# A change to a kernel

A Trainium2 kernel in raw Bass for eight cores. Each change is traced through the code before it is run; then its result is given, and at the end why.

## The inputs

From the reference program:

~~~python
kernel_name = 'mk_decoder_preln_d1_seqx_r4_022de9'
~~~

The reference program's inputs, by name, type and shape, before any split over the cores:

~~~text
x: float32 [4, 512, 1024]
ctx_4096: float32 [4, 64, 1024]
mask_SxS2_bk0: bool [512, 64]
L0_attn_ln_w: float32 [1024]
L0_attn_ln_b: float32 [1024]
L0_attn_Wq: float32 [1024, 1024]
L0_attn_Wk: float32 [256, 1024]
L0_attn_Wv: float32 [256, 1024]
L0_attn_Wo: float32 [1024, 1024]
L0_xattn_w_q: float32 [1024, 1024]
L0_xattn_w_k: float32 [256, 1024]
L0_xattn_w_v: float32 [256, 1024]
L0_xattn_w_out: float32 [1024, 1024]
L0_ffn_route_w: float32 [8, 1024]
L0_ffn_A: float32 [8, 16, 1024]
L0_ffn_Bw: float32 [8, 1024, 16]
~~~

## The kernel

This version passes the check below. Parts that the changes do not touch are left out, as marked.

~~~python
from contextlib import ExitStack
import concourse.bass as bass
from concourse import mybir
F32 = mybir.dt.float32
F16 = mybir.dt.float16
BF16 = mybir.dt.bfloat16
I32 = mybir.dt.int32
U8 = mybir.dt.uint8
ACT = mybir.ActivationFunctionType
ALU = mybir.AluOpType
AX = mybir.AxisListType
CORES = 8
P = 128
B, S, D = 4, 512, 1024
HALVES = CORES // B
SQ = S // HALVES
C = 64
H, G, DH = 32, 8, 32
R = H // G
E, LR = 8, 16
NT = S // P
QT = SQ // P
KC = D // P
KV = G * DH
# ... lines 25 to 32 left out
PAIRS = R // 2
HP = H // 2
PER_G = PAIRS * NT
STEPS = HP * NT
LATE = KC * D // 2
class Chain:
    def __init__(self, eng, sem):
        self.eng, self.sem, self.n = eng, sem, 0
    def link(self, ins):
        self.n += 1
        ins.then_inc(self.sem, 1)
        self.eng.wait_ge(self.sem, self.n)
# ... lines 45 to 49 left out
def rsqrt(eng, ch, out, v, tmp, iters=3):
# ... lines 51 to 67 left out
def norm_factors(dve, ch, norm, t):
    own = slice(t, t + 1)
    v, r = norm["va"][:, own], norm["rs"][:, own]
    tmp = norm["tmp"][:, own]
    ch.link(dve.tensor_scalar(v, norm["mv"][:, t, 1:2], EPS, None, ALU.add))
# ... lines 73 to 77 left out
    ch.link(dve.tensor_scalar(v, norm["mv"][:, t, 0:1], -1.0, None, ALU.mult))
    return dve.tensor_tensor(v, v, r, ALU.mult)
def normalise(act, z, norm, xt, t):
    return act.activation(z[:, t, :], xt[:, t, :], ACT.Identity, scale=norm["rs"][:, t:t + 1], bias=norm["va"][:, t:t + 1])
def ring_wait(eng, sem, use, ring):
    if use >= ring:
# ... lines 84 to 94 stand in the diff
    ch.link(dve.tensor_scalar(mean, total, 1.0 / size, None, ALU.mult))
    ch.link(dve.tensor_scalar(steps, pos, mean, None, ALU.mult))
    ch.link(dve.tensor_scalar(steps.bitcast(I32), steps.bitcast(I32), EXPONENT, None, ALU.bitwise_and))
    return dve.tensor_scalar(steps, steps, 1.5, None, ALU.mult)
def round_row(eng, row, step):
    return eng.tensor_scalar(row, row, step, step, ALU.add, ALU.subtract)
# ... lines 101 to 103 left out
def rows_of_wo(keep):
    places = [keep["Wo"]] + keep["late"]
    rows = [p[:].bitcast(F32).rearrange("p (j n) -> p j n", n=D) for p in places]
    return [r[:, j, :] for r in rows for j in range(r.shape[1])]
def project(nc, a, keep):
    ctx = ExitStack()
    with ctx:
        def sb(name, shape, dt):
            return ctx.enter_context(nc.sbuf_tensor("p_" + name, shape, dt))
        def sem(name):
            return ctx.enter_context(nc.semaphore("p_" + name))
        xt, wm, wr, cst, headsK, headsQ, Vs, id16 = (keep[n] for n in ("xt", "wm", "wr", "cst", "headsK", "headsQ", "Vs", "id16"))
        id32, wsum_o, pos_o = keep["id32"], keep["wsum_o"], keep["pos_o"]
        nat_o = rows_of_wo(keep)
        raw_k = sb("raw_k", [P, KC, KV], F32)
        raw_v = sb("raw_v", [P, KC, KV], F32)
# ... lines 120 to 126 stand in the diff
        ones = keep["ones"]
        magic = sb("magic", [P, 1], F32)
        junk = sb("junk", [P, 2, D], BF16)
        wsum = sb("wsum", [P, 2], F32)
        wpart = sb("wpart", [P, KC // 2], F32)
# ... lines 132 to 147 stand in the diff
        sq = sb("sq", [P, NT], F32)
# ... lines 149 to 151 left out
        psA = ctx.enter_context(nc.psum_tensor("p_psA", [P, 4, S], F32))
        psT = [ctx.enter_context(nc.psum_tensor(f"p_psT{i}", [P, S], F32)) for i in range(2)]
        psX = ctx.enter_context(nc.psum_tensor("p_psX", [P, S], F32))
        psW = ctx.enter_context(nc.psum_tensor("p_psW", [P, 5], F32))
        lnw_rows = psA[:, 0:2].rearrange("p a n -> p (a n)")
        lnb_rows = psA[:, 2:4].rearrange("p a n -> p (a n)")
        psQ = [psT[0][:], psT[1][:], psX[:], psA[:, 0]]
        GUESS_K, TOTAL_V, TOTAL_K, TOTAL_Q, GUESS_O = range(5)
        x_in = [sem(f"x_in{t}") for t in range(NT)]
        ident_in, ln_in, angles_in, pos_k_in, pos_o_in = sem("ident_in"), sem("ln_in"), sem("angles_in"), sem("pos_k_in"), sem("pos_o_in")
# ... lines 162 to 168 stand in the diff
        q_full = sem("q_full")
        guessed_k, guessed_o, nat_k_round = sem("guessed_k"), sem("guessed_o"), sem("nat_k_round")
        summed_k, summed_v, summed_q = sem("summed_k"), sem("summed_v"), sem("summed_q")
        totalled, total_read = sem("totalled"), sem("total_read")
# ... lines 173 to 176 left out
        limited = [sem(f"limited{n}") for n in range(3)]
        limited_act, limited_dve = sem("limited_act"), sem("limited_dve")
        cos_k, turned_k, k_hi, k_lo = sem("cos_k"), sem("turned_k"), sem("k_hi"), sem("k_lo")
# ... lines 180 to 191 stand in the diff
        def unit_in(u):
            n, kp = divmod(u, KP)
# ... lines 194 to 199 left out
        def own_heads(i):
# ... lines 201 to 207 stand in the diff
            return own[:, :, DH:2 * DH], turn_c[:, buf, at].rearrange("p (h d) -> p h d", d=DH), own[:, :, 0:DH]
# ... lines 209 to 216 stand in the diff
            sp.dma_start(raw_v[:], a["wvT"].rearrange("p (k n) -> p k n", k=KC)).then_inc(raw_v_in, 16)
            sp.dma_start(raw_k[:], a["wkT"].rearrange("p (k n) -> p k n", k=KC)).then_inc(raw_k_in, 16)
            for k in range(KC):
                sp.dma_start(raw_q[:, k, :], a["wqT"][:, k * D:(k + 1) * D]).then_inc(raw_q_in[k], 16)
            nat = a["wo_nat"].rearrange("(p j) n -> p j n", p=P)
            for j in range(ROWS_O):
                sp.dma_start(nat_o[j], nat[:, j, :]).then_inc(nat_o_in[j], 16)
        @block.tensor
        def _(pe):
            def total(use, chunks):
                if use == TOTAL_V:
                    pe.wait_ge(total_read, 1)
                elif use >= TOTAL_K:
                    pe.wait_ge(scaled[(WV, WK, WQ)[use - TOTAL_K]], 1)
                for i, src in enumerate(chunks):
                    mm = pe.matmul(psW[:, use:use + 1], ones[:], src, start=(i == 0), stop=(i == len(chunks) - 1))
                mm.then_inc(totalled, 1)
            def transpose_act(t):
                pe.wait_ge(q_magic, t + 1)
                for n in range(2):
                    ring_wait(pe, t_free, 2 * t + n, 2)
                    for j in range(KP):
# ... lines 239 to 271 stand in the diff
                    pe.wait_ge(limited_act, LIMITED_ON_ACT.index(u) + 1)
                elif u in LIMITED_ON_DVE:
                    pe.wait_ge(limited_dve, LIMITED_ON_DVE.index(u) + 1)
                else:
# ... lines 276 to 291 stand in the diff
                for n in range(2):
                    act.wait_ge(t_full, 2 * t + n + 1)
                    act.activation(aT[:, KP * n:KP * n + KP, t * P:(t + 1) * P], psT[n][:].rearrange("p (k q) -> p k q", k=KP),
                                   ACT.Copy, bias=-MAGIC).then_inc(t_free, 1)
# ... lines 296 to 298 left out
            def limit_unit(u):
                act.wait_ge(clipped[WQ], u + 1)
                act.activation(unit_out(u), unit_in(u), ACT.Copy, bias=-MAGIC).then_inc(limited_act, 1)
            def values_high(t):
                act.wait_ge(kv_full, t + 1)
                act.activation(Vs[:, t, :, 0:DH], psA[:, t, KV:2 * KV].rearrange("p (g d) -> p g d", g=G), ACT.Copy,
                               scale=sx[:, t:t + 1]).then_inc(v_hi, 1)
# ... lines 306 to 310 left out
            def queries_high(i):
# ... lines 312 to 315 left out
                buf, at = turn_half(i)
# ... lines 317 to 321 left out
            def sum_wq(i):
                for k in (2 * i, 2 * i + 1):
                    act.wait_ge(raw_q_in[k], 16)
                if i >= 1:
                    act.wait_ge(summed_q, i)
# ... lines 327 to 338 stand in the diff
            add_pair(raw_v[:], wsum[:, 0:1]).then_inc(summed_v, 1)
# ... lines 340 to 368 stand in the diff
                pool.wait_ge(tok_scale, t // 2 + 1)
                pool.tensor_scalar(y[t], y[t], sq[:, t:t + 1], MAGIC, ALU.mult, ALU.add).then_inc(q_magic, 1)
            def divide(n, w):
                pool.wait_ge(scaled[n], 1)
                pool.tensor_scalar(w, w, wr[:, n:n + 1], MAGIC, ALU.mult, ALU.add).then_inc(rounded[n], 1)
# ... lines 374 to 379 left out
            def limit_unit(u):
                pool.wait_ge(clipped[WQ], u + 1)
                pool.tensor_scalar(unit_out(u), unit_in(u), 1.0, -MAGIC, ALU.mult, ALU.add).then_inc(limited[WQ], 1)
            def turn_keys(t):
                pool.wait_ge(cos_k, t + 1)
                own = slice(t * KV, (t + 1) * KV)
                pool.tensor_tensor(turn_c[:, 0, own], turn_c[:, 0, own], turn_s[:, 0, own], ALU.add).then_inc(turned_k, 1)
            def keys_low():
                pool.wait_ge(k_hi, 1)
                k_ = headsK.rearrange("p t g c -> p (t g) c")
                pool.tensor_tensor(k_[:, :, 2 * DH:], turn_c[:, 0].rearrange("p (h d) -> p h d", d=DH), k_[:, :, 0:DH],
                                   ALU.subtract).then_inc(k_lo, 1)
# ... lines 392 to 398 stand in the diff
                pool.tensor_tensor(lower, whole, upper, ALU.subtract)
            pool.wait_ge(raw_v_in, 16)
            divide(WV, raw_v[:])
# ... lines 402 to 406 left out
            limit(WK, raw_k[:], Wt[:, :, 0:KV])
            to_integers(2)
            to_integers(3)
# ... lines 410 to 422 stand in the diff
            for i in range(HALF_TURNS):
# ... lines 424 to 430 left out
        def _(dve):
# ... lines 432 to 435 left out
            dve.wait_ge(ident_in, 16)
            ch.link(dve.tensor_copy(id16[:], id32[:]))
            def stats(t):
                dve.wait_ge(x_in[t], 16)
                tile_stats(dve, ch, mv[:, t, :], bn[:, t, :], xt[:, t, :], held[:, 0:1])
# ... lines 441 to 447 stand in the diff
                for _ in range(3):
# ... lines 449 to 458 left out
            def largest(t):
                add_bias(t)
                ins = dve.tensor_reduce(am[:, t:t + 1], y[t], AX.X, ALU.max, apply_absolute_value=True)
                if t % 2 == 1:
                    ch.link(ins)
# ... lines 464 to 468 left out
            def scale_of(n, use, size):
                dve.wait_ge(totalled, use + 1)
                ch.link(dve.tensor_scalar(wm[:, n:n + 1], psW[:, use:use + 1], 1.0 / size, EPS, ALU.mult, ALU.max))
                dve.reciprocal(wr[:, n:n + 1], wm[:, n:n + 1]).then_inc(scaled[n], 1)
            def clip(n, w):
                return dve.tensor_scalar(w, w, MAGIC + 1, MAGIC - 1, ALU.min, ALU.max).then_inc(clipped[n], 1)
            def clip_unit(u):
# ... lines 476 to 480 left out
                if u in LIMITED_ON_DVE:
                    dve.wait_ge(clipped[WQ], u + 1)
                    dve.tensor_scalar(unit_out(u), unit_in(u), MAGIC, None, ALU.subtract).then_inc(limited_dve, 1)
# ... lines 484 to 490 stand in the diff
            def turn_keys(t):
                dve.wait_ge(v_hi, t + 1)
                turn(psA[:, t, 0:KV], KV, sx_k[:, t:t + 1], t, 0, t * KV).then_inc(cos_k, 1)
                dve.scalar_tensor_tensor(Vs[:, t, :, DH + 1:], psA[:, t, KV:2 * KV].rearrange("p (g d) -> p g d", g=G),
                                         sx[:, t:t + 1], Vs[:, t, :, 0:DH], ALU.mult, ALU.subtract).then_inc(kv_free, 1)
            stats(0)
# ... lines 497 to 505 stand in the diff
            dve.wait_ge(total_read, GUESS_K + 1)
            ch.link(dve.tensor_scalar(step_k[:], pos_k[:], guess[:], None, ALU.mult))
            ch.link(dve.tensor_scalar(step_k[:].bitcast(I32), step_k[:].bitcast(I32), EXPONENT, None, ALU.bitwise_and))
# ... lines 509 to 526 stand in the diff
            ch.link(dve.tensor_scalar(sx_k[:], sx[:], wm[:, WK:WK + 1], 1.0 / SHRINK, ALU.mult, ALU.mult))
            dve.wait_ge(angles_in, 32)
            scale_of(WQ, TOTAL_Q, D * D)
            dve.wait_ge(scaled[WQ], 1)
# ... lines 531 to 551 stand in the diff
                    lower, whole, upper = query_parts(i)
                    dve.tensor_tensor(lower, whole, upper, ALU.subtract)
EARLY = PER_G + 6
# ... lines 555 to 557 left out
def rows_at(step):
    def before(step):
        return min(FIRST + 2 * step, EARLY + step, STEPS)
# ... lines 561 to 567 stand in the diff
NE = E * LR
# ... lines 569 to 575 stand in the diff
def dve_chunks(h):
    return 2 if h % 2 == 1 and h < HP * KC // (2 * KC - 2) or h in (HP - 4, HP - 3, HP - 1) else 1
def attend(nc, a, keep, parts):
    ctx = ExitStack()
    with ctx:
        def sb(name, shape, dt):
            return ctx.enter_context(nc.sbuf_tensor("a_" + name, shape, dt))
        def pb(name, shape, dt=F32):
            return ctx.enter_context(nc.psum_tensor("a_" + name, shape, dt))
        def sem(name):
            return ctx.enter_context(nc.semaphore("a_" + name))
        xt, Wo, wr, cst, headsK, headsQ, Vs, id16 = (keep[n] for n in ("xt", "Wo", "wr", "cst", "headsK", "headsQ", "Vs", "id16"))
        kB, vB, ctx_kv = keep["kB"], keep["vB"], keep["ctx_kv"]
        whole, z, norm, mb = (keep[n] for n in ("whole", "z", "norm", "mb"))
        wm, wsum_o, nat_o, nat_o_in = keep["wm"], keep["wsum_o"], rows_of_wo(keep), keep["nat_o_in"]
        step_o = keep["step_o"]
        junk = sb("junk", [P, 2, D], BF16)
# ... lines 593 to 597 left out
        st = sb("st", [P, ST_RING, 1 + PAIRS, S], F16)
# ... lines 599 to 601 left out
        nm = sb("nm", [P, 2, NT, PAIRS], F16)
# ... lines 603 to 612 left out
        psT = pb("psT", [P, 2 * S], F16)
        psM = [pb(f"psM{i}", [P, S]) for i in range(2)]
        psS = [pb(f"psS{i}", [P, S]) for i in range(2)]
        psC = pb("psC", [P, S])
        psO = [pb(f"psO{i}", [P, S]) for i in range(2)]
        first_banks = psM + psO + psS
        wo_sum = psC[:, 2 * C + KV:2 * C + KV + 1]
        O = [bank[:, 0:NT * (DH + 1)].rearrange("p (t c) -> p t c", t=NT) for bank in psO]
        fixed = sem("fixed")
        raw_in = [sem(f"raw_in{i}") for i in range(RAW_RING)]
        scaled, clipped, split_hi = sem("scaled"), sem("clipped"), sem("split_hi")
        done = [sem(f"done{i}") for i in range(RAW_RING)]
        wo_total, nat_o_round, summed_o, wo_scaled = (sem(n) for n in ("wo_total", "nat_o_round", "summed_o", "wo_scaled"))
        ctx_in, whole_in, ctx_full = sem("ctx_in"), sem("whole_in"), sem("ctx_full")
        t_full, t_free = sem("t_full"), sem("t_free")
# ... lines 628 to 634 stand in the diff
        o_scale, o_magic, o_int = sem("o_scale"), sem("o_magic"), sem("o_int")
# ... lines 636 to 642 stand in the diff
        t_order += [("out", t) for t in range(QT)]
        assert len(t_order) == T_USES
        t_place = {use: i for i, use in enumerate(t_order)}
# ... lines 646 to 688 left out
        def _(pe):
            def t_bank(*use):
                ring_wait(pe, t_free, t_place[use], 1)
                return psT
            def stack(g, n):
                bank = t_bank("stack", g, n)
# ... lines 695 to 697 left out
                for i in range(2):
                    for t in range(QT):
                        at = (S if n == 0 else 0) + i * SQ + t * P
                        mm = pe.transpose(bank[0:96, at:at + P], headsQ[:, t, R * g + 2 * n + i, :], id16[:])
                mm.then_inc(t_full, 1)
            def rows(w):
                g, pr, t = w // PER_G, w // NT % PAIRS, w % NT
                pe.wait_ge(t_free, t_place["stack", g, pr] + 1)
                bank, ring = bank_of(w)
                ring_wait(pe, m_free, w, ring)
                pe.matmul(bank[:], st[0:96, g % ST_RING, 1 + pr, t * P:(t + 1) * P], st[0:96, g % ST_RING, 0, :],
                          start=True, stop=True).then_inc(m_full, 1)
# ... lines 710 to 732 stand in the diff
                pe.matmul(psS[step % 2][:], st[0:97, g % ST_RING, 0, c * P:(c + 1) * P], st[0:97, g % ST_RING, 1 + pr, :],
                          start=True, stop=True).then_inc(s_full, 1)
            def weigh(h, t):
# ... lines 736 to 741 left out
                bank = O[h % 2]
# ... lines 743 to 748 left out
            def project_context(step):
# ... lines 750 to 754 left out
                for i, k in (divmod(n, KC) for n in share):
                    if i < 2:
                        mm = pe.matmul(psC[:, i * C:(i + 1) * C], wk[:, k, i * P:(i + 1) * P], cf[:, k, 0, :], start=(k == 0), stop=(k == KC - 1))
                    else:
                        mm = pe.matmul(psC[:, 2 * C:2 * C + KV], cf[:, k].rearrange("p a c -> p (a c)"), wv[:, k, :],
                                       start=(k == 0), stop=(k == KC - 1))
# ... lines 761 to 772 stand in the diff
            for step in range(STEPS):
                g, i = divmod(step, PER_G)
# ... lines 775 to 781 left out
                if i == MAX_AT and g + 1 < G:
                    max_rows(g + 1)
                if i in STACK_AT and g + 3 < G:
                    stack(g + 3, STACK_AT[i])
# ... lines 786 to 792 stand in the diff
                if CTX_AT <= step < CTX_AT + CTX_STEPS:
                    project_context(step)
# ... lines 795 to 801 stand in the diff
                for k in range(KC):
                    mm = pe.transpose(bank[:, k * P:(k + 1) * P], qi[:, t, k * P:(k + 1) * P], id16[:])
                mm.then_inc(t_full, 1)
            transpose_out(0)
            for t in range(QT):
                pe.wait_ge(t_free, t_place["out", t] + 1)
                for n in range(2):
                    use = STEPS + 2 * t + n
                    ring_wait(pe, m_free, use, 2)
                    for k in range(KC):
                        mm = pe.matmul(psM[use % 2][:], oT[:, t, k, :], Wo[:, k * D + n * S:k * D + (n + 1) * S], start=(k == 0), stop=(k == KC - 1))
# ... lines 813 to 819 stand in the diff
                act.wait_ge(t_full, t_place["stack", g, n] + 1)
                first, num = ((0, 2), (2, 1))[n]
                act.activation(st[0:96, g % ST_RING, first:first + num, :].rearrange("p a q -> p (a q)"), psT[0:96, 0:num * S],
# ... lines 823 to 834 stand in the diff
                    act.wait_ge(pv_done, h - 2)
                act.wait_ge(s_full, step + 1)
                act.activation(pt[:, h % 3, c, :], psS[step % 2][:], ACT.Exp).then_inc(s_free, 1)
            def split_high(i):
                n, at, cols = pieces[i]
# ... lines 840 to 848 stand in the diff
                wait_piece(act, i)
                if i == rounds[0]:
                    act.wait_ge(wo_scaled, 1)
                act.activation(w, w, ACT.Identity, scale=wr[:, WO:WO + 1], bias=magic[:]).then_inc(scaled, 1)
# ... lines 853 to 863 stand in the diff
                if step > 0:
                    exps(step)
                if step < 2:
                    lay_stack(2, step)
                if i == MAX_AT and g + 1 < G:
# ... lines 869 to 876 stand in the diff
                    else:
                        scale_piece(i)
            act.wait_ge(o_scale, 1)
            act.activation(y[:, 1, :], att[:, 1, :], ACT.Identity, scale=osq[:, 1:2], bias=magic[:]).then_inc(o_magic, 1)
            for t in range(QT):
                act.wait_ge(t_full, t_place["out", t] + 1)
# ... lines 883 to 910 left out
        def _(dve):
# ... lines 912 to 929 left out
            def split_low(i):
                n, at, cols = pieces[i]
                dve.wait_ge(split_hi, splits.index(i) + 1)
                dve.scalar_tensor_tensor(parts[n][1][:, at:at + cols], raw[:, i % RAW_RING, 0:cols], UP, parts[n][0][:, at:at + cols],
                                         ALU.mult, ALU.subtract).then_inc(done[i % RAW_RING], 1)
            def clip_piece(i):
                w = raw[:, i % RAW_RING, :]
                dve.wait_ge(scaled, rounds.index(i) + 1)
                dve.tensor_scalar(w, w, MAGIC + 1, MAGIC - 1, ALU.min, ALU.max).then_inc(clipped, 1)
# ... lines 939 to 946 stand in the diff
                maxima(w)
            dve.wait_ge(mask_in, 16)
            dve.tensor_scalar(mb[:], mk[:], -MASKED, MASKED, ALU.mult, ALU.add)
            for step in range(STEPS):
# ... lines 951 to 954 left out
                if h >= 1 and c < dve_chunks(h - 1):
# ... lines 956 to 963 stand in the diff
                    dve.tensor_scalar(cst[:, 3:4], wm[:, WO:WO + 1], 1.0 / QB, None, ALU.mult)
# ... lines 965 to 1001 left out
            ch.link(dve.tensor_scalar(va, norm["mv"][:, :, 1], EPS, None, ALU.add))
            rsqrt(dve, ch, rs, va, norm["tmp"][:])
            ch.link(dve.tensor_scalar(va, norm["mv"][:, :, 0], -1.0, None, ALU.mult))
# ... lines 1005 to 1009 left out
NH = 2 * R
# ... lines 1011 to 1014 left out
def finish(nc, a, keep, parts, out):
    ctx = ExitStack()
    with ctx:
        def sb(name, shape, dt):
            return ctx.enter_context(nc.sbuf_tensor("b_" + name, shape, dt))
        def pb(name, shape, dt=F32):
            return ctx.enter_context(nc.psum_tensor("b_" + name, shape, dt))
        def sem(name):
            return ctx.enter_context(nc.semaphore("b_" + name))
# ... lines 1024 to 1046 left out
        xt = keep["xt"]
# ... lines 1048 to 1066 left out
        psX = [pb(f"psX{i}", [P, S]) for i in range(2)]
        psQ = [pb(f"psQ{i}", [P, S]) for i in range(2)]
        psW = [pb(f"psW{i}", [P, S]) for i in range(2)]
        psC = pb("psC", [P, NH, C])
        psV = pb("psV", [P, S])
        O = psV[:, 0:4 * 2 * (DH + 1)].rearrange("p (a h c) -> p a h c", a=4, h=2)
        fixed = sem("fixed")
# ... lines 1074 to 1115 left out
        def _(pe):
# ... lines 1117 to 1153 left out
            def scores(u):
                t, gp = divmod(u, GP)
                if t == 0:
                    pe.wait_ge(q_free, gp + 1)
                if u == 0:
                    pe.wait_ge(fixed, 1)
                    pe.wait_ge(ctx_lo, 1)
                ring_wait(pe, c_free, u, 1)
                pe.matmul(psC[:], idb[:], bc(mb[:, t, :], 1, NH), start=True, stop=False)
                for i in range(2):
                    g = 2 * gp + i
                    q = [p[:, g, t * P:(t + 1) * P] for p in qT]
                    mm = products(psC[:, R * i:R * i + R, :], three(q, [p[:, g] for p in kB]), first=False, last=(i == 1))
                mm.then_inc(c_full, 1)
# ... lines 1168 to 1202 left out
            def expert_rows(t):
                pe.wait_ge(x_free, x_place["ln3", t, 1] + 1)
                bank = q_bank(q_exp(t))
# ... lines 1206 to 1209 left out
            def transpose_wh(t):
                pe.wait_ge(wh_ready, t + 1)
                bank = x_bank("wh", t, 0)
                pe.transpose(bank[:, 0:P], wh[:, t].rearrange("p e r -> p (e r)"), idf[:]).then_inc(x_full, 1)
            def expert_out(t, n):
                pe.wait_ge(x_free, x_place["wh", t, 0] + 1)
# ... lines 1216 to 1222 stand in the diff
            for gp in range(2):
# ... lines 1224 to 1332 left out
            def stats(t):
                tile_stats(dve, ch, norm["mv"][:, t, :], norm["bn"][:, t, :], xt[:, t, :], held[:])
# ... lines 1335 to 1421 left out
def build(nc, a, out):
    ctx = ExitStack()
    with ctx:
        def sb(name, shape, dt):
            return ctx.enter_context(nc.sbuf_tensor(name, shape, dt))
# ... lines 1427 to 1429 left out
        keep = {
            "xt": sb("xt", [P, NT, D], F32),
# ... lines 1432 to 1435 left out
            "id16": sb("id16", [P, P], F16),
            "id32": sb("id32", [P, P], F32),
            "ones": sb("ones", [P, P], F32),
            "late": [sb(f"wq_late_{p}", [P, LATE], F16) for p in ("hi", "lo")],
            "wsum_o": sb("wsum_o", [P, 1 + ROWS_O], F32),
            "pos_o": sb("pos_o_rows", [P, ROWS_O], F32),
            "step_o": sb("step_o", [P, ROWS_O], F32),
            "nat_o_in": [ctx.enter_context(nc.semaphore(f"nat_o_in{j}")) for j in range(ROWS_O)],
# ... lines 1444 to 1453 left out
        parts = {n: [sb(f"{n}_{p}", [P, cols], F16)[:] for p in ("hi", "lo")] for n, cols in SPLITS}
# ... lines 1455 to 1459 left out
def kernel(x, ctx_4096, mask_SxS2_bk0, L0_attn_ln_w, L0_attn_ln_b, L0_attn_Wq, L0_attn_Wk, L0_attn_Wv, L0_attn_Wo,
# ... lines 1461 to 1473 left out
        return ((np.arange(rows, dtype=np.float32) + np.float32(0.5)) * np.float32(D // LANES)).reshape(P, rows // P)
    shared = {
# ... lines 1476 to 1478 left out
        "woT": chunked(np.asarray(L0_attn_Wo).T),
        "wk_nat": np.asarray(L0_attn_Wk),
# ... lines 1481 to 1488 stand in the diff
        "wv": chunked(np.asarray(L0_xattn_w_v).T),
        "wout": chunked(np.asarray(L0_xattn_w_out).T),
# ... lines 1491 to 1495 left out
    for core in range(CORES):
        b, half = divmod(core, HALVES)
        own = slice(half * SQ, (half + 1) * SQ)
# ... lines 1499 to 1508 left out
~~~

## The check

Each version is built for the chip and then run in the instruction-level simulator with its race detector on. The run must end, and the outputs must be finite and agree with the reference within bounds. A version can fail by a data race, a semaphore race, a deadlock, NaN or inf, wrong values, a read of memory that it has not written, or a refusal by the build. The simulator fills memory that was never written with NaN and refuses most reads of bytes that still belong to an earlier tile.

## Change 1, to the kernel above

~~~diff
--- before.py
+++ after.py
@@ -84,11 +84,12 @@
         eng.wait_ge(sem, use - ring + 1)
 def keep_warm(pe, num, bank, lhs, rhs):
     for _ in range(num):
-        pe.matmul(bank[:], lhs, rhs, start=True, stop=True)
-WARM_KEYS, WARM_QUERIES, WARM_OUT, WARM_NORM = 10, 8, 10, 24
+        pe.matmul(bank, lhs, rhs, start=True, stop=True)
+WARM_KEYS, WARM_QUERIES, WARM_OUT, WARM_NORM = 20, 8, 10, 24
 WARM_PROJECT = 24
 WARM_TURN = (5, 7)
 WARM_EXPERT = (19, 2, 2)
+SUMS_PROJECT = 2
 WQ, WK, WV, WO = range(4)
 ROWS_K, ROWS_O = KV // P, D // P
 def spacing(dve, ch, steps, pos, mean, total, size):
@@ -120,7 +121,6 @@
         raw_q = sb("raw_q", [P, KC, D], F32)
         nat_k = sb("nat_k", [P, ROWS_K, D], F32)
         Wt = sb("Wt", [P, KC, 2 * KV + D], F16)
-        lnc = sb("lnc", [P, 2, KC], F32)
         cs = sb("cs", [P, NT, DH], F32)
         sn = sb("sn", [P, NT, DH], F32)
         pos_k = sb("pos_k", [P, ROWS_K], F32)
@@ -132,16 +132,18 @@
         wguess = sb("wguess", [P, 1], F32)
         guess = sb("guess", [P, 1], F32)
         step_k = sb("step_k", [P, ROWS_K], F32)
-        y_first = sb("y", [P, 2, D], F32)
+        y_all = sb("y", [P, NT, D], F32)
         step_o = keep["step_o"]
         aT = sb("aT", [P, KC, S], F16)
-        turn_c = sb("turn_c", [P, 2, D], F32)
+        turn_c = sb("turn_c", [P, 3, D], F32)
         turn_s = sb("turn_s", [P, 2, D], F32)
-        y = [y_first[:, 0], y_first[:, 1], turn_s[:, 0], turn_s[:, 1]]
+        lnr = turn_c[0:1, 1:3, :]
+        y = [y_all[:, t] for t in range(NT)]
         bn = sb("bn", [P, NT, 12], F32)
         mv = sb("mv", [P, NT, 2], F32)
         va = sb("va", [P, NT], F32)
         held = sb("held", [P, 1], F32)
+        moments = sb("moments", [P, QT, 3], F32)
         rs = sb("rs", [P, NT], F32)
         tmp = sb("tmp", [P, NT], F32)
         am = sb("am", [P, NT], F32)
@@ -162,7 +164,8 @@
         nat_k_in, raw_k_in, raw_v_in = sem("nat_k_in"), sem("raw_k_in"), sem("raw_v_in")
         raw_q_in = [sem(f"raw_q_in{k}") for k in range(KC)]
         fixed = sem("fixed")
-        ln_full, ln_read = sem("ln_full"), sem("ln_read")
+        ln_full, lnw_read, ln_read = sem("ln_full"), sem("lnw_read"), sem("ln_read")
+        moment, act_stats = sem("moment"), sem("act_stats")
         tok_scale, q_magic = sem("tok_scale"), sem("q_magic")
         t_full, t_free = sem("t_full"), sem("t_free")
         kv_full, kv_free = sem("kv_full"), sem("kv_free")
@@ -180,12 +183,14 @@
         cos_done, turned, turned_last, hi_done = sem("cos_done"), sem("turned"), sem("turned_last"), sem("hi_done")
         v_hi = sem("v_hi")
         nat_o_in = keep["nat_o_in"]
+        nat_o_round = sem("nat_o_round")
         dve_links = sem("dve_links")
         block = ctx.enter_context(nc.Block())
         HALF_TURNS = 2 * QT
         UNITS_Q = KC
         KP = KC // 2
         SCALED_ON_POOL = (3, 5, 7)
+        KEYS_AFTER = {3: (0, 1), 5: (2, 3)}
         LIMITED_ON_ACT = (3, 6)
         LIMITED_ON_DVE = (7,)
         LIMITED_ON_POOL = tuple(u for u in range(UNITS_Q) if u not in LIMITED_ON_ACT + LIMITED_ON_DVE)
@@ -201,7 +206,7 @@
             n, t = divmod(i, QT)
             return headsQ[:, t, n * (H // 2):(n + 1) * (H // 2)]
         def turn_half(i):
-            return (1 + i // 2) % 2, slice(i % 2 * S, (i % 2 + 1) * S)
+            return 1 + i // 2, slice(i % 2 * S, (i % 2 + 1) * S)
         def query_parts(i):
             buf, at = turn_half(i)
             own = own_heads(i)
@@ -209,8 +214,6 @@
         @block.sync
         def _(sp):
             sp.dma_start(id32[:], a["ident"]).then_inc(ident_in, 16)
-            sp.dma_start(lnc[:, 0, :], a["ln_w"]).then_inc(ln_in, 16)
-            sp.dma_start(lnc[:, 1, :], a["ln_b"]).then_inc(ln_in, 16)
             for t in range(NT):
                 sp.dma_start(xt[:, t, :], a["x"][t * P:(t + 1) * P, :]).then_inc(x_in[t], 16)
             sp.dma_start(nat_k[:], a["wk_nat"].rearrange("(p j) n -> p j n", p=P)).then_inc(nat_k_in, 16)
@@ -239,33 +242,39 @@
                         k = KP * n + j
                         mm = pe.transpose(psT[n][:, j * P:(j + 1) * P], y[t][:, k * P:(k + 1) * P], id32[:])
                     mm.then_inc(t_full, 1)
-            pe.wait_ge(ident_in, 16)
             pe.wait_ge(ln_in, 32)
-            for i, rows in enumerate((lnw_rows, lnb_rows)):
-                for k in range(KC):
-                    mm = pe.transpose(rows[:, k * P:(k + 1) * P], lnc[:, i, k:k + 1].broadcast_to([P, P]), id32[:])
+            pe.wait_ge(fixed, 2)
+            for i in range(2):
+                for n in range(2):
+                    mm = pe.matmul(psA[:, 2 * i + n], ones[0:1, :], lnr[:, i, n * S:(n + 1) * S], start=True, stop=True)
                 mm.then_inc(ln_full, 1)
-            pe.wait_ge(fixed, 2)
             pe.wait_ge(guessed_k, 1)
             total(GUESS_K, [wguess[:]])
             pe.wait_ge(summed_v, 1)
             total(TOTAL_V, [wsum[:, 0:1]])
             pe.wait_ge(summed_k, 1)
             total(TOTAL_K, [wsum[:, 1:2]])
-            for t in range(NT):
+            for t in range(QT):
                 transpose_act(t)
-            keep_warm(pe, WARM_KEYS, psX, ones[:].bitcast(F16)[:, 0:P], Wt[:, 0, 0:S])
-            pe.wait_ge(ln_read, 1)
-            pe.wait_ge(limited[WK], 1)
-            pe.wait_ge(limited[WV], 1)
-            for t in range(NT):
+            keep_warm(pe, WARM_KEYS, psX[:, 0:2 * P], ones[:].bitcast(F16)[:, 0:P], ones[:].bitcast(F16))
+            def project_kv(t):
                 pe.wait_ge(t_free, 2 * t + 2)
                 for k in range(KC):
                     mm = pe.matmul(psA[:, t], aT[:, k, t * P:(t + 1) * P], Wt[:, k, 0:2 * KV], start=(k == 0), stop=(k == KC - 1))
                 mm.then_inc(kv_full, 1)
+            pe.wait_ge(lnw_read, 1)
+            pe.wait_ge(limited[WK], 1)
+            pe.wait_ge(limited[WV], 1)
+            project_kv(0)
             pe.wait_ge(summed_q, KC // 2)
             total(TOTAL_Q, [wpart[:, i:i + 1] for i in range(KC // 2)])
-            keep_warm(pe, WARM_QUERIES, psX, Wt[:, 0, 0:P], Wt[:, 0, 0:S])
+            project_kv(1)
+            for t in range(QT, NT):
+                transpose_act(t)
+            pe.wait_ge(ln_read, 1)
+            for t in range(QT, NT):
+                project_kv(t)
+            keep_warm(pe, WARM_QUERIES, psX[:], Wt[:, 0, 0:P], Wt[:, 0, 0:S])
             for u in range(UNITS_Q):
                 n, kp = divmod(u, KP)
                 if u in LIMITED_ON_ACT:
@@ -276,16 +285,16 @@
                     pe.wait_ge(limited[WQ], LIMITED_ON_POOL.index(u) + 1)
                 if u == KP:
                     pe.wait_ge(kv_free, 1)
+                    pe.wait_ge(guessed_o, 1)
+                    total(GUESS_O, [wsum_o[:, 0:1]])
                 for k in (2 * kp, 2 * kp + 1):
                     for t in range(QT):
                         mm = pe.matmul(psQ[2 * n + t], aT[:, k, t * P:(t + 1) * P],
                                        Wt[:, k, 2 * KV + n * S:2 * KV + (n + 1) * S], start=(k == 0), stop=(k == KC - 1))
                         if k == KC - 1:
                             mm.then_inc(q_full, 1)
-            pe.wait_ge(guessed_o, 1)
-            total(GUESS_O, [wsum_o[:, 0:1]])
             pe.wait_ge(cos_done, 1)
-            keep_warm(pe, WARM_PROJECT, psT[0], Wt[:, 0, 0:P], Wt[:, 0, 0:S])
+            keep_warm(pe, WARM_PROJECT, psT[0][:], Wt[:, 0, 0:P], Wt[:, 0, 0:S])
         @block.scalar
         def _(act):
             def lay_act(t):
@@ -327,12 +336,26 @@
                 else:
                     act.wait_ge(summed_k, 1)
                 add_pair(raw_q[:, 2 * i:2 * i + 2, :], wpart[:, i:i + 1]).then_inc(summed_q, 1)
+            def moments_of(t):
+                act.wait_ge(x_in[t], 16)
+                own = moments[:, t - QT]
+                act.activation(junk[:, t % 2, :], xt[:, t, :], ACT.Copy, scale=-1.0 / D, accum_out=own[:, 0:1]).then_inc(moment, 1)
+                act.wait_ge(moment, t - QT + 1)
+                act.activation(junk[:, t % 2, :], xt[:, t, :], ACT.Square, bias=own[:, 0:1], accum_out=own[:, 1:2]).then_inc(act_stats, 1)
+            def sum_wo(j):
+                act.wait_ge(nat_o_round, j + 1)
+                act.activation(junk[:, j % 2, :], nat_o[j], ACT.Abs, accum_out=wsum_o[:, 1 + j:2 + j])
+            act.dma_start(lnr[:, 0, :], a["ln_w"].unsqueeze(0)).then_inc(ln_in, 16)
+            act.dma_start(lnr[:, 1, :], a["ln_b"].unsqueeze(0)).then_inc(ln_in, 16)
             act.dma_start(pos_k[:], a["pos_k"]).then_inc(pos_k_in, 16)
+            act.wait_ge(fixed, 2)
+            moments_of(2)
+            moments_of(3)
             act.dma_start(cs[:], a["cos"].rearrange("(t p) d -> p t d", p=P)).then_inc(angles_in, 16)
             act.dma_start(sn[:], a["sin"].rearrange("(t p) d -> p t d", p=P)).then_inc(angles_in, 16)
             act.dma_start(pos_o[:], a["pos_o"]).then_inc(pos_o_in, 16)
-            act.wait_ge(fixed, 2)
             act.wait_ge(nat_k_in, 16)
+            act.wait_ge(act_stats, QT)
             add_pair(nat_k[:], wguess[:]).then_inc(guessed_k, 1)
             act.wait_ge(raw_v_in, 16)
             act.wait_ge(guessed_k, 1)
@@ -340,29 +363,31 @@
             act.wait_ge(nat_k_round, ROWS_K)
             act.wait_ge(summed_v, 1)
             add_pair(nat_k[:], wsum[:, 1:2]).then_inc(summed_k, 1)
-            sum_wq(0)
-            lay_act(0)
-            sum_wq(1)
-            lay_act(1)
-            sum_wq(2)
-            lay_act(2)
+            for i in range(3):
+                sum_wq(i)
+            for t in range(QT):
+                lay_act(t)
             sum_wq(3)
-            lay_act(3)
             act.wait_ge(scaled[WQ], 1)
             for u in range(UNITS_Q):
                 if u not in SCALED_ON_POOL:
                     scale_unit(u)
-                if u in (1, 2, 4, 6):
-                    values_high((1, 2, 4, 6).index(u))
+                if u in (1, 2):
+                    lay_act(QT + u - 1)
+                if u == KP - 1:
+                    act.wait_ge(nat_o_in[0], 16)
+                    act.wait_ge(summed_q, KC // 2)
+                    act.activation(junk[:, 0, :], nat_o[0], ACT.Abs, accum_out=wsum_o[:, 0:1]).then_inc(guessed_o, 1)
+                if u in KEYS_AFTER:
+                    for t in KEYS_AFTER[u]:
+                        values_high(t)
                 if u - 1 in LIMITED_ON_ACT:
                     limit_unit(u - 1)
-            act.wait_ge(pos_o_in, 16)
-            act.wait_ge(nat_o_in[0], 16)
-            act.wait_ge(summed_q, KC // 2)
-            act.activation(junk[:, 0, :], nat_o[0], ACT.Abs, accum_out=wsum_o[:, 0:1]).then_inc(guessed_o, 1)
             keys_high()
             for i in range(HALF_TURNS):
                 queries_high(i)
+                if i < SUMS_PROJECT:
+                    sum_wo(i)
         @block.gpsimd
         def _(pool):
             def to_integers(t):
@@ -392,7 +417,7 @@
             def turn_queries(i):
                 pool.wait_ge(cos_done, i + 1)
                 buf, at = turn_half(i)
-                pool.tensor_tensor(turn_c[:, buf, at], turn_c[:, buf, at], turn_s[:, buf, at], ALU.add).then_inc(turned, 1)
+                pool.tensor_tensor(turn_c[:, buf, at], turn_c[:, buf, at], turn_s[:, buf % 2, at], ALU.add).then_inc(turned, 1)
             def queries_low(i):
                 pool.wait_ge(hi_done, i + 1)
                 lower, whole, upper = query_parts(i)
@@ -410,13 +435,13 @@
             pool.wait_ge(scaled[WQ], 1)
             scale_unit(3)
             limit_unit(0)
+            limit_unit(1)
             scale_unit(5)
-            limit_unit(1)
             limit_unit(2)
+            turn_keys(0)
+            turn_keys(1)
             scale_unit(7)
             limit_unit(4)
-            turn_keys(0)
-            turn_keys(1)
             limit_unit(5)
             turn_keys(2)
             turn_keys(3)
@@ -441,7 +466,7 @@
             def weigh_centred(t):
                 if t == 0:
                     dve.wait_ge(ln_full, 2)
-                dve.scalar_tensor_tensor(y[t], xt[:, t, :], mv[:, t, 0:1], lnw_rows, ALU.subtract, ALU.mult)
+                return dve.scalar_tensor_tensor(y[t], xt[:, t, :], mv[:, t, 0:1], lnw_rows, ALU.subtract, ALU.mult)
             def ln_factors():
                 ch.link(dve.tensor_scalar(va[:], mv[:, :, 1], 1.0 + EPS, EPS * EPS, ALU.mult, ALU.add))
                 ch.link(dve.tensor_scalar(rs[:].bitcast(I32), va[:].bitcast(I32), -0.5, RSQRT_SEED, ALU.mult, ALU.add))
@@ -484,7 +509,7 @@
             def turn(src, width, scale, t, buf, at):
                 n, hd = width // DH, DH // 2
                 src = src.rearrange("p (h d) -> p h d", d=DH)
-                c_, s_ = (b_[:, buf, at:at + width].rearrange("p (h d) -> p h d", d=DH) for b_ in (turn_c, turn_s))
+                c_, s_ = (b_[:, at:at + width].rearrange("p (h d) -> p h d", d=DH) for b_ in (turn_c[:, buf], turn_s[:, buf % 2]))
                 dve.scalar_tensor_tensor(c_, src, scale, bc(cs[:, t, :], 1, n), ALU.mult, ALU.mult)
                 dve.scalar_tensor_tensor(s_[:, :, 0:hd], src[:, :, hd:DH], scale, bc(sn[:, t, 0:hd], 1, n), ALU.mult, ALU.mult)
                 return dve.scalar_tensor_tensor(s_[:, :, hd:DH], src[:, :, 0:hd], scale, bc(sn[:, t, hd:DH], 1, n), ALU.mult, ALU.mult)
@@ -497,9 +522,13 @@
             stats(1)
             weigh_centred(0)
             weigh_centred(1)
-            stats(2)
-            stats(3)
+            dve.wait_ge(act_stats, QT)
+            dve.tensor_scalar(mv[:, QT:, 0], moments[:, :, 0], -1.0, None, ALU.mult)
+            ch.link(dve.tensor_scalar(mv[:, QT:, 1], moments[:, :, 1], 1.0 / D, None, ALU.mult))
             ln_factors()
+            weigh_centred(2)
+            weigh_centred(3).then_inc(lnw_read, 1)
+            dve.wait_ge(lnw_read, 1)
             dve.wait_ge(pos_k_in, 16)
             dve.wait_ge(totalled, GUESS_K + 1)
             dve.tensor_scalar(guess[:], psW[:, GUESS_K:GUESS_K + 1], 1.0 / (D * KV), None, ALU.mult).then_inc(total_read, 1)
@@ -509,18 +538,16 @@
             ch.link(dve.tensor_scalar(step_k[:], step_k[:], 1.5, None, ALU.mult))
             for j in range(ROWS_K):
                 round_row(dve, nat_k[:, j, :], step_k[:, j:j + 1]).then_inc(nat_k_round, 1)
+            scale_of(WV, TOTAL_V, D * KV)
             largest(0)
+            scale_of(WK, TOTAL_K, D * KV)
             largest(1)
             token_scales(0)
-            scale_of(WV, TOTAL_V, D * KV)
-            weigh_centred(2)
-            weigh_centred(3)
-            scale_of(WK, TOTAL_K, D * KV)
-            largest(2)
             dve.wait_ge(rounded[WV], 1)
             clip(WV, raw_v[:])
             dve.wait_ge(rounded[WK], 1)
             clip(WK, raw_k[:])
+            largest(2)
             largest(3)
             token_scales(1)
             dve.wait_ge(scaled[WK], 1)
@@ -531,21 +558,26 @@
             ch.link(dve.tensor_scalar(sx_q[:], sx[:, 0:QT], wm[:, WQ:WQ + 1], DH**-0.5 / SHRINK, ALU.mult, ALU.mult))
             for u in range(UNITS_Q):
                 clip_unit(u)
-                if u >= 3 and u < 7:
-                    turn_keys(u - 3)
+                if u in KEYS_AFTER:
+                    for t in KEYS_AFTER[u]:
+                        turn_keys(t)
+            dve.wait_ge(totalled, GUESS_O + 1)
+            dve.wait_ge(pos_o_in, 16)
+            ch.link(spacing(dve, ch, step_o[:], pos_o[:], guess[:], psW[:, GUESS_O:GUESS_O + 1], D * P))
             for i in range(HALF_TURNS):
                 buf, at = turn_half(i)
-                if i == 2:
-                    dve.wait_ge(k_lo, 1)
+                if i == QT:
+                    dve.wait_ge(turned_k, NT)
                 dve.wait_ge(q_full, i + 1)
                 turn(psQ[i], S, sx_q[:, i % QT:i % QT + 1], i % QT, buf, at.start).then_inc(cos_done, 1)
+                if i < SUMS_PROJECT:
+                    dve.wait_ge(nat_o_in[i], 16)
+                    round_row(dve, nat_o[i], step_o[:, i:i + 1]).then_inc(nat_o_round, 1)
                 if i == HALF_TURNS - 1:
                     dve.wait_ge(cos_done, i + 1)
-                    dve.tensor_tensor(turn_c[:, buf, at], turn_c[:, buf, at], turn_s[:, buf, at], ALU.add).then_inc(turned_last, 1)
+                    dve.tensor_tensor(turn_c[:, buf, at], turn_c[:, buf, at], turn_s[:, buf % 2, at], ALU.add).then_inc(turned_last, 1)
             ch.link(dve.tensor_scalar(cst[:, 1:2], wm[:, WV:WV + 1], 1.0 / SHRINK, None, ALU.mult))
             dve.tensor_scalar(cst[:, 2:3], cst[:, 1:2], QB, None, ALU.mult)
-            dve.wait_ge(totalled, GUESS_O + 1)
-            spacing(dve, ch, step_o[:], pos_o[:], guess[:], psW[:, GUESS_O:GUESS_O + 1], D * P)
             for i in range(HALF_TURNS):
                 if low_on_dve(i):
                     dve.wait_ge(hi_done, i + 1)
@@ -561,7 +593,7 @@
     return range(before(step), before(step + 1))
 LOAD_LAG = 3
 ST_RING = 4
-T_USES = 2 * G + G + QT
+T_USES = 2 * G + PAIRS + G - 1 + QT
 PIECE = D
 RAW_RING = 3
 UP = 64.0
@@ -569,7 +601,7 @@
 SPLITS = (("wq", KC * D - LATE), ("ra", KC * (NE + E)))
 STREAM = (("wq", KC * D - LATE), ("ra", KC * (NE + E)), ("woT", KC * D))
 STREAM_STEPS = STEPS - 4
-ROUNDS_EARLY, SUMS_EARLY, SUM_STEPS, TOTAL_AT = 4, 3, (1, 3, 5, 7, 9), 12
+TOTAL_AT = 12
 WHOLE = (("wk", KC * KV), ("wv", KC * KV), ("bw", D))
 CTX_AT, CTX_STEPS = STEPS // 4, STEPS * 3 // 4 - 1
 EARLY_PAIRS = HP - 4
@@ -628,7 +660,6 @@
         m_full, m_free = sem("m_full"), sem("m_free")
         s_full, s_free = sem("s_full"), sem("s_free")
         zeroed = sem("zeroed")
-        max_laid = sem("max_laid")
         max_row = [sem(f"max_row{i}") for i in range(2)]
         lo_dve, lo_pool = sem("lo_dve"), sem("lo_pool")
         pv_done, o_free = sem("pv_done"), sem("o_free")
@@ -636,7 +667,7 @@
         mask_in, ln_scale = sem("mask_in"), sem("ln_scale")
         dve_links = sem("dve_links")
         block = ctx.enter_context(nc.Block())
-        t_order = [("stack", 0, 0), ("stack", 0, 1), ("stack", 1, 0), ("max", 0), ("stack", 1, 1), ("stack", 2, 0), ("stack", 2, 1)]
+        t_order = [("stack", 0, 0), ("stack", 0, 1), ("first_max", 0), ("first_max", 1), ("stack", 1, 0), ("stack", 1, 1), ("stack", 2, 0), ("stack", 2, 1)]
         assert rows_at(2).stop >= 2 * PER_G and rows_at(1).stop <= 2 * PER_G
         for g in range(G):
             t_order += [("max", g + 1)] * (g + 1 < G) + [("stack", g + 3, n) for n in range(2) if g + 3 < G]
@@ -710,23 +741,21 @@
             def max_rows(g):
                 pe.wait_ge(m_free, PER_G * (g + 1))
                 bank = t_bank("max", g)
-                if g == 0:
-                    for pr in range(PAIRS):
-                        for t in range(NT):
-                            mm = pe.transpose(bank[0:1, pr * S + t * P:pr * S + (t + 1) * P], nm[:, 0, t, pr:pr + 1], id16[:])
-                    mm.then_inc(t_full, 1)
-                    return
                 for t in range(NT):
                     mm = pe.transpose(bank[0:PAIRS, t * P:(t + 1) * P], nm[:, g % 2, t, :], id16[:])
+                mm.then_inc(t_full, 1)
+            def first_max_rows(pr):
+                pe.wait_ge(m_free, NT * (pr + 1))
+                bank = t_bank("first_max", pr)
+                for t in range(NT):
+                    mm = pe.transpose(bank[0:1, t * P:(t + 1) * P], nm[:, 0, t, pr:pr + 1], id16[:])
                 mm.then_inc(t_full, 1)
             def scores(step):
                 g, pr, c = step // PER_G, step // NT % PAIRS, step % NT
                 if step == 0:
                     pe.wait_ge(fixed, 2)
-                if step == 0:
-                    pe.wait_ge(max_laid, PAIRS - 1)
-                elif step == PER_G - NT:
-                    pe.wait_ge(t_free, t_place["max", 0] + 1)
+                if step < PER_G and c == 0:
+                    pe.wait_ge(t_free, t_place["first_max", pr] + 1)
                 elif step % PER_G == 0:
                     pe.wait_ge(max_row[g % 2], 16 * PAIRS * ((g + 1) // 2))
                 ring_wait(pe, s_free, step, 2)
@@ -761,12 +790,15 @@
                 if step == CTX_AT + CTX_STEPS - 1:
                     mm.then_inc(ctx_full, 1)
             stack(0, 0)
+            for w in range(NT):
+                rows(w)
             stack(0, 1)
-            for w in range(PER_G):
+            for w in range(NT, PER_G):
                 rows(w)
+            first_max_rows(0)
+            scores(0)
+            first_max_rows(1)
             stack(1, 0)
-            max_rows(0)
-            scores(0)
             stack(1, 1)
             for w in range(PER_G, FIRST):
                 rows(w)
@@ -786,7 +818,7 @@
                 if h >= 2:
                     weigh(h - 2, c)
                 if step == TOTAL_AT:
-                    pe.wait_ge(summed_o, ROWS_O)
+                    pe.wait_ge(summed_o, ROWS_O - SUMS_PROJECT)
                     for j in range(ROWS_O):
                         mm = pe.matmul(wo_sum, keep["ones"][:], wsum_o[:, 1 + j:2 + j], start=(j == 0), stop=(j == ROWS_O - 1))
                     mm.then_inc(wo_total, 1)
@@ -795,7 +827,7 @@
             for h in range(HP - 2, HP):
                 for t in range(NT):
                     weigh(h, t)
-            keep_warm(pe, WARM_OUT, psS[0], st[0:96, 0, 0, 0:P], st[0:96, 0, 0, :])
+            keep_warm(pe, WARM_OUT, psS[0][:], st[0:96, 0, 0, 0:P], st[0:96, 0, 0, :])
             def transpose_out(t):
                 pe.wait_ge(o_int, t + 1)
                 bank = t_bank("out", t)
@@ -813,7 +845,7 @@
                     mm.then_inc(m_full, 1)
                     if t == 0 and n == 0:
                         transpose_out(1)
-            keep_warm(pe, WARM_NORM, psS[0], st[0:96, 0, 0, 0:P], st[0:96, 0, 0, :])
+            keep_warm(pe, WARM_NORM, psS[0][:], st[0:96, 0, 0, 0:P], st[0:96, 0, 0, :])
         @block.scalar
         def _(act):
             def lay_stack(g, n):
@@ -823,12 +855,10 @@
                                ACT.Copy).then_inc(t_free, 1)
             def lay_max(g):
                 act.wait_ge(t_full, t_place["max", g] + 1)
-                if g == 0:
-                    for pr in range(PAIRS):
-                        act.activation(st[96:97, 0, 1 + pr, :], psT[0:1, pr * S:(pr + 1) * S],
-                                       ACT.Copy).then_inc(t_free if pr == PAIRS - 1 else max_laid, 1)
-                    return
                 act.activation(ms[:, g % 2, :], psT[0:PAIRS, 0:S], ACT.Copy).then_inc(t_free, 1)
+            def lay_first_max(pr):
+                act.wait_ge(t_full, t_place["first_max", pr] + 1)
+                act.activation(st[96:97, 0, 1 + pr, :], psT[0:1, 0:S], ACT.Copy).then_inc(t_free, 1)
             def exps(step):
                 h, c = divmod(step, NT)
                 if h >= 3 and c == 0:
@@ -840,9 +870,9 @@
                 wait_piece(act, i)
                 act.activation(parts[n][0][:, at:at + cols], raw[:, i % RAW_RING, 0:cols], ACT.Copy, scale=UP).then_inc(split_hi, 1)
             def sum_wo(j):
-                act.wait_ge(nat_o_round, j + 1)
-                if j >= 2:
-                    act.wait_ge(summed_o, j - 1)
+                act.wait_ge(nat_o_round, j - SUMS_PROJECT + 1)
+                if j >= SUMS_PROJECT + 2:
+                    act.wait_ge(summed_o, j - SUMS_PROJECT - 1)
                 act.activation(junk[:, j % 2, :], nat_o[j], ACT.Abs, accum_out=wsum_o[:, 1 + j:2 + j]).then_inc(summed_o, 1)
             def scale_piece(i):
                 w = raw[:, i % RAW_RING, :]
@@ -853,11 +883,10 @@
             act.wait_ge(fixed, 1)
             lay_stack(0, 0)
             lay_stack(0, 1)
+            lay_first_max(0)
+            exps(0)
+            lay_first_max(1)
             lay_stack(1, 0)
-            for j in range(SUMS_EARLY):
-                sum_wo(j)
-            lay_max(0)
-            exps(0)
             lay_stack(1, 1)
             for step in range(STEPS):
                 g, i = divmod(step, PER_G)
@@ -869,8 +898,8 @@
                     lay_max(g + 1)
                 if i in STACK_AT and g + 3 < G:
                     lay_stack(g + 3, STACK_AT[i])
-                if step in SUM_STEPS:
-                    sum_wo(SUMS_EARLY + SUM_STEPS.index(step))
+                if 1 <= step <= ROWS_O - SUMS_PROJECT:
+                    sum_wo(SUMS_PROJECT + step - 1)
                 for i in pieces_at(step):
                     if i in splits:
                         split_high(i)
@@ -939,8 +968,6 @@
             def round_wo(j):
                 dve.wait_ge(nat_o_in[j], 16)
                 round_row(dve, nat_o[j], step_o[:, j:j + 1]).then_inc(nat_o_round, 1)
-            for j in range(ROUNDS_EARLY):
-                round_wo(j)
             for w in range(PER_G):
                 maxima(w)
             for w in range(PER_G, FIRST):
@@ -956,8 +983,8 @@
                     low(h - 1, c)
                 if h >= 3 and c == 2:
                     divide(h - 3)
-                if step < ROWS_O - ROUNDS_EARLY:
-                    round_wo(ROUNDS_EARLY + step)
+                if SUMS_PROJECT + step < ROWS_O:
+                    round_wo(SUMS_PROJECT + step)
                 if step == TOTAL_AT:
                     dve.wait_ge(wo_total, 1)
                     weight_scale(dve, ch, wm, wr, WO, wo_sum, D * D).then_inc(wo_scaled, 1)
@@ -1216,7 +1243,7 @@
                 bank = w_bank("expert", t, n)
                 pe.matmul(bank[:], whT[:, t, :], bw[:, n * S:(n + 1) * S], start=True, stop=True).then_inc(w_full, 1)
             def fill(num):
-                keep_warm(pe, num, psC, parts["wq"][0][:, 0:P], parts["wq"][0][:, 0:S].rearrange("p (h c) -> p h c", c=C))
+                keep_warm(pe, num, psC[:], parts["wq"][0][:, 0:P], parts["wq"][0][:, 0:S].rearrange("p (h c) -> p h c", c=C))
             for t in range(QT):
                 transpose_z("ln", t)
                 fill(WARM_TURN[t])
@@ -1481,8 +1508,8 @@
         "wo_nat": np.asarray(L0_attn_Wo),
         "pos_k": positions(KV),
         "pos_o": positions(D),
-        "ln_w": np.ascontiguousarray(np.asarray(L0_attn_ln_w).reshape(KC, P).T),
-        "ln_b": np.ascontiguousarray(np.asarray(L0_attn_ln_b).reshape(KC, P).T),
+        "ln_w": np.asarray(L0_attn_ln_w),
+        "ln_b": np.asarray(L0_attn_ln_b),
         "ident": np.eye(P, dtype=np.float32),
         "wq": np.ascontiguousarray(chunked(np.asarray(L0_xattn_w_q).T).reshape(P, KC, G, P).transpose(0, 2, 1, 3).reshape(P, -1)),
         "wk": chunked(np.asarray(L0_xattn_w_k).T),
~~~

### Trace

1. Hunks, in order.
- `keep_warm` takes a ready AP; `WARM_KEYS` becomes 20; `SUMS_PROJECT = 2` is new.
- project memory: `lnc` dropped, `y_all` has four rows (+8 KiB), `turn_c` has three (+4 KiB), `lnr` is a view of `turn_c` row 0, `moments` is new.
- project semaphores: `lnw_read`, `moment`, `act_stats`, a local `nat_o_round`. `turn_half` gives buffers 1 and 2; `turn_s` is indexed with `buf % 2`.
- project PE: LN rows come from K=1 matmuls; `project_kv` is split around `TOTAL_Q` and the later transposes; `GUESS_O` moves to `u == KP`.
- project ACT: moments of tiles 2 and 3, reordered `lay_act`, `values_high` in pairs, two `sum_wo`.
- project Pool and DVE: reordered units, key turns in pairs, two rounded rows of Wo.
- attend: `first_max` uses replace `max 0`; `scores(0)` moves ahead of the second maximum; Wo sums start at row 2.
- finish: `psC[:]` in `fill`. Host: `ln_w` and `ln_b` unchunked.

2. LN rows. Who writes `lnr` before PE reads it? Two ACT DMAs raise `ln_in` to 32, and `pe.wait_ge(ln_in, 32)` waits for both in full. `ones` is covered by `pe.wait_ge(fixed, 2)`. Shapes are [1,128] and [1,512] into one bank each, four banks of `psA`. The query turns overwrite `turn_c` rows 1 and 2 much later, on DVE, behind `dve.wait_ge(ln_full, 2)`. Ordered.

3. `psA` reuse. `project_kv(0)` and `(1)` write banks 0 and 1, where `lnw_rows` lies. The last reader is `weigh_centred(3).then_inc(lnw_read, 1)`, and PE has `pe.wait_ge(lnw_read, 1)`. Banks 2 and 3 hold `lnb_rows`; PE waits on `ln_read` before `project_kv(2)`. The line that raises `ln_read` is left out.

4. Moments. `own[:, 0:1]` receives −mean, and the second activation waits for `moment` at 1, then 2, before using it as bias. Square sums (x − mean)², DVE divides by D, and `dve.wait_ge(act_stats, QT)` precedes the read. `junk` is next written by `add_pair(nat_k...)`, behind `act.wait_ge(act_stats, QT)`. The removed `x_in` waits for tiles 2 and 3 reach DVE through ACT. `ch.link` on the second mv write covers the first on the FIFO queue. Values agree with mean and variance.

5. Can project deadlock? PE's `TOTAL_Q` needs `summed_q` at 4; ACT reaches that after `lay_act(1)`, which needs only the first two transposes. `scaled[WQ]` then frees ACT for units 0 and 1 and `lay_act(2)`, whose transposes need `q_magic` 3, given by Pool ahead of its own `scaled[WQ]` wait. At `u == 3` ACT raises `guessed_o`, then waits for `kv_full` 1 and 2. DVE's key turn 0 raises `kv_free`, so PE passes `u == 4`. Pool `turn_keys(0)` needs `cos_k` 1, after DVE's `clip_unit(3)`, whose input Pool scaled first. `clip_unit(5)` needs Pool's scale 5, issued before the key turns. At the end `scale_unit(7)` precedes `limit_unit(4)`. No cycle appears.

6. Is `psW` touched by two engines together? `total(4)` waits on `scaled[WQ]`, raised after DVE's read of column 3; DVE reads column 4 only at `totalled` 5. Closed.

7. `turn_s[:, 0]` at `i == 2`: the last readers are Pool's key adds, closed by `dve.wait_ge(turned_k, NT)`. `turn_c` row 0 is left alone, so `k_lo` is no longer needed.

8. Wo rows. `round_row` on `nat_o[0]` follows `totalled` 5, hence the ACT read that raised `guessed_o`; `step_o` is linked. In attend, DVE rounds rows 2 to 7 at steps 0 to 5; ACT sums row 2 at step 1 on count 1 and row 7 at step 6 on count 6. Row 4 waits for `summed_o` 1, the previous user of junk slot 0. PE waits for 6, all of them. Counts agree. The project sums carry no increment; what the block's end does is not printed.

9. SBUF in project: the printed large buffers come to about 132,500 bytes, and `keep`'s known ones to roughly 73,000, against about 212,800. Some allocations are left out, so no refusal can be shown.

10. `t_order` in attend: 8 initial uses, stacks 16 in all, `first_max` 2, `max` 7, out 2, total 27; `T_USES` is 16+2+7+2 = 27. PE issues stack 0/0, 0/1, first_max 0, first_max 1, stack 1/0, 1/1, the list's order, and ACT lays them in that order.

11. What does `scores(0)` overwrite? It writes `psS[step % 2]` = `psS[0]`. But `first_banks = psM + psO + psS` lends six banks to the first `rows`. `bank_of` is left out; taken in list order with a ring of six, w=0,1 use `psM`, 2,3 use `psO`, w=4 uses `psS[0]`, w=5 `psS[1]`, and w=6,7 return to `psM`. That also leaves w=8 on `psM[0]` for the later ring of two.
The readers of these banks are DVE's `maxima(w)`, one `m_free` each, as the counts `PER_G * (g + 1)` and `NT * (pr + 1)` show. Formerly `max_rows(0)` stood before `scores(0)` and waited for `m_free` at 8, so `maxima(4)` and `(5)` were done.

12. Which waits remain before `scores(0)`? `rows(6)` and `rows(7)` wait for `m_free` 1 and 2. `first_max_rows(0)` has `pe.wait_ge(m_free, NT * (pr + 1))`, that is 4, covering w=0 to 3. Then come `fixed` and `t_free` at `t_place["first_max", 0] + 1` = 3, raised by ACT's copy of `psT`, which depends on the same PE transposes. `ring_wait(pe, s_free, 0, 2)` does nothing. `first_max_rows(1)`, with `m_free` 8, now comes after.
So nothing requires `m_free` at 5 before PE writes `psS[0]`, while DVE may still be reading the w=4 result there. The Trainium skill's PSUM page says a TensorE write and a VectorE read on one bank and quadrant must be kept apart by software, as the hardware does not arbitrate.
In practice `maxima(4)` may well finish while PE transposes and ACT copies, so values could come out right, but the pair stays unordered. `scores(1)` onward follows the wait for 8 and is safe.

13. Weighing. Project, the LN rows and the counts hold on the printed lines. The strongest fault is the PSUM write of `scores(0)` against `maxima(4)`, left unordered when the wait for 8 moved behind it. It rests on `bank_of` following `first_banks`. The expected outcome is a report from the race detector on `psS[0]`.

Verdict before the run: it fails with a data race (chance of passing: 20 in 100).

### Result

The version failed with a data race.

~~~text
PsumBankConflict: PSUM bank conflict (core 0): PE WRITE(a_psS0) and the earlier DVE READ(a_psS0) both use PSUM bank 3, partitions 0-31, and nothing orders them: the earlier instruction is DVE instruction #114 and engine PE is only synchronized with DVE instructions through #113.
Prior Instruction I-2488 : DVE TensorReduce wait:S[a_m_full]>=5 out=[dt.float16@a_nm_set+1:[[16, 128], [1, 1]]] in=[dt.float32@a_psS0_set:[[512, 128], [1, 512]]] op=AluOpType.max axis=AxisListType.X negate=True  update:S[a_m_free]++1
Current Instruction I-728 :  PE Matmult wait:S[a_t_free]>=3 out=[dt.float32@a_psS0_set:[[512, 128], [1, 512]]] in=[dt.float16@a_st_set+512:[[6144, 97], [1, 512]], dt.float16@a_st_set:[[6144, 97], [1, 128]]] start_tensor_calc=True stop_tensor_calc=True tile_size=(128, 128) tile_position=(0, 0)  update:S[a_s_full]++1
~~~

## Trying a fix

Steps 11 and 12 found this fault: `a_psS0` is `psS[0]`. The earlier read, waiting for `a_m_full` 5, is `maxima(4)`, DVE #114. The PE write waiting for `a_t_free` 3 is `scores(0)`. It must also wait for `m_free` 5, which is `NT + 1`.

~~~diff
--- before.py
+++ after.py
@@ -755,4 +755,5 @@
                 if step == 0:
                     pe.wait_ge(fixed, 2)
+                    pe.wait_ge(m_free, NT + 1)
                 if step < PER_G and c == 0:
                     pe.wait_ge(t_free, t_place["first_max", pr] + 1)
~~~

Count 5 of `m_free` comes from `maxima(4)`, whose `rows(4)` PE has already issued, so the wait closes the bank without a cycle. `scores(0)` stays ahead of `first_max_rows(1)`, whose wait for 8 covers `psS[1]` before `scores(1)`. No count or space changes. The remaining risk is a later fault in the reordered maxima or the Wo sums that this stop hid. Chance of passing: 84 in 100.

The patched version passed the check.

The pass confirms that the added wait for `NT + 1`, which is 5, orders `maxima(4)` before `scores(0)` and brings no deadlock; the patched version was not run on a chip. It cures the fault. It gives up only the overlap of `maxima(4)` with `scores(0)`, which still precedes `first_max_rows(1)`. The same wait could stand in the main sequence just before the call `scores(0)`.

## Why change 1 failed

The rule is the one on the Trainium skill's PSUM page: software must order a TensorE write against a VectorE read of one bank and quadrant. Before the change, `max_rows(0)` stood ahead of `scores(0)` and waited for `PER_G * (g + 1)`, which is 8 and includes all the first maxima. If the two overlap on a chip, it raises `PSUM_COLLISION` and the read can return wrong data; this was not run.

The trace in hindsight. The forecast of the change was right, and steps 11 and 12 decided it.

Recounted, one statement is false, and the verdict does not rest on it: step 1 calls `lnr` a view of `turn_c` row 0, but `turn_c[0:1, 1:3, :]` is partition 0 of rows 1 and 2, as step 2 takes it.

Step 11 rested on the left-out `bank_of`, read as a ring of six in list order; the message settles it for w=4. Its remark that w=8 lands on `psM[0]` stays unconfirmed. Step 3 rested on the left-out line that raises `ln_read`, and step 8 on what the block's end does. The patched version adds one wait and passed, so the simulator found no fault in those places, and the build gave no space refusal of the kind that step 9 left open. No second fault showed.

To carry over. When a matmul moves ahead of a wait, take the bank it writes, find the last reader from an earlier use of that bank, and check that the count still waited for includes that reader; here 4 where 5 was needed.
